# A change to a kernel

A Trainium2 kernel in raw Bass. Each change is traced through the code before it is run; then its result is given, and at the end why.

## The inputs

From the reference program:

~~~python
kernel_name = 'mk_early_fusion_d2_tok_img1024_r4_3a2726'
~~~

The reference program's inputs, by name, type and shape:

~~~text
x: float32 [16, 3, 128, 128]
txt: float32 [16, 77, 256]
L0_tok_W: float32 [256, 768]
L0_tok_b: float32 [256]
L0_attn_Wq: float32 [256, 256]
L0_attn_bq: float32 [256]
L0_attn_Wk: float32 [256, 256]
L0_attn_bk: float32 [256]
L0_attn_Wv: float32 [256, 256]
L0_attn_bv: float32 [256]
L0_attn_Wo: float32 [256, 256]
L0_attn_bo: float32 [256]
L0_ffn_gate_w: float32 [16, 256]
L0_ffn_e_bias: float32 [16]
L0_ffn_gate_proj: float32 [16, 128, 256]
L0_ffn_up_proj: float32 [16, 128, 256]
L0_ffn_down_proj: float32 [16, 256, 128]
L0_ffn_shared_gate_w: float32 [128, 256]
L0_ffn_shared_up_w: float32 [128, 256]
L0_ffn_shared_down_w: float32 [256, 128]
L1_attn_Wv: float32 [256, 256]
L1_attn_bv: float32 [256]
L1_attn_Wo: float32 [256, 256]
L1_attn_bo: float32 [256]
L1_ffn_w_gate: float32 [1024, 256]
L1_ffn_w_up: float32 [1024, 256]
L1_ffn_w_down: float32 [256, 1024]
~~~

## The kernel

This version passes the check below. Parts that the changes do not touch are left out, as marked.

~~~python
from contextlib import ExitStack
import numpy as np
import concourse.bass as bass
from concourse import mybir
ALU = mybir.AluOpType
ACT = mybir.ActivationFunctionType
AX = mybir.AxisListType
F32 = mybir.dt.float32
BF16 = mybir.dt.bfloat16
F16 = mybir.dt.float16
U32 = mybir.dt.uint32
P = 128
D = 256
KT = D // P
IMAGES = 16
PATCHES = 64
TEXT = 77
SEQ = PATCHES + TEXT
ROWS = IMAGES * SEQ
TILES = -(-ROWS // P)
PADDED = TILES * P
EMB_K = 768 // P
EMB_TILES = IMAGES * PATCHES // P
PAIR = 2
PASSES = TILES // PAIR
HEADS = 16
DH = D // HEADS
HH = HEADS // KT
REM = SEQ - P
HR = HH * REM
VC = 3 * DH + 1
# ... lines 32 to 34 left out
EXPERTS = 16
BRANCHES = EXPERTS + 1
INTER = 128
GROUPS = 4
TOPK = 4
CHUNK = 3 * P
CHUNKS = PADDED // CHUNK
# ... lines 42 to 45 left out
LN_EPS = 1e-5
LOWEST = -3.0e38
def for_each(eng, count, body):
    body(0)
    with eng.Fori(1, count) as i:
        body(i)
def steps(eng, step, peeled, lag):
    for tau in range(PAIR * peeled):
        step(tau, tau % PAIR)
    if peeled < PASSES:
        with eng.Fori(peeled, PASSES) as i:
            for u in range(PAIR):
                step(PAIR * i + u, u)
    for tau in range(TILES, TILES + lag):
        step(tau, tau % PAIR)
def exists(t):
    return not isinstance(t, int) or 0 <= t < TILES
def reuses(t, slots=PAIR):
    return not isinstance(t, int) or t >= slots
def is_first(i):
    return isinstance(i, int) and i == 0
class Chain:
    def __init__(self, eng, semaphore):
        self.eng, self.semaphore, self.base, self.n, self.per_pass = eng, semaphore, 0, 0, 0
# ... lines 70 to 74 left out
    def link(self, instruction):
        instruction.then_inc(self.semaphore, 1)
        self.n += 1
        self.eng.wait_ge(self.semaphore, self.base + self.n)
def fusion_kernel(nc, patches_t, txt, w_emb_t, b_emb, w_qkv, b_qkv, w_o0, b_o0, w_gate_t, e_bias,
# ... lines 80 to 82 left out
    with ctx:
        def sb(name, shape, dt=F32):
            return ctx.enter_context(nc.sbuf_tensor(name, shape, dt))
        def sem(name):
            return nc.alloc_semaphore(name=name)
# ... lines 88 to 90 left out
        v_dram = dram("v_dram", [PADDED, HEADS * VC], BF16)
        o_dram = dram("o_dram", [PADDED, D])
        h = sb("h", [P, TILES, D])
        qT = sb("qT", [P, KT, PADDED])
        kT = sb("kT", [P, KT, PADDED])
        stats = sb("stats", [P, TILES, 6])
        mean_var = sb("mean_var", [P, TILES, 2])
        rstd = sb("rstd", [P, TILES])
        shift = sb("shift", [P, TILES])
        expo = sb("expo", [P, TILES])
        ident = sb("ident", [P, P])
# ... lines 102 to 107 stand in the diff
        wgate_sb = sb("wgate_sb", [P, KT, EXPERTS])
        bqkv_sb = sb("bqkv_sb", [P, 3 * D])
# ... lines 110 to 112 left out
        ebias_sb = sb("ebias_sb", [P, EXPERTS])
        ffn_up_q = sb("ffn_up_q", [P, KT, 2 * INNER], BF16)
        ffn_down_q = sb("ffn_down_q", [P, IB, D], BF16)
        w_scale = sb("w_scale", [P, 3])
        cos_sb = sb("cos_sb", [P, TILES, 2 * DH])
        sin_sb = sb("sin_sb", [P, TILES, 2 * DH])
# ... lines 119 to 124 stand in the diff
        moe_up = BRANCHES * 2 * INTER
        region = sb("region", [P, 18600])
# ... lines 127 to 156 left out
        bank = [ctx.enter_context(nc.psum_tensor(f"bank{n}", [P, BANK], F32)) for n in range(8)]
        def col(t, n=1):
            return lambda x: x[:, bass.ds(t, 1), :].rearrange("p a c -> p (a c)")
        def tile_cols(x, t):
            return x[:, :, bass.ds(P * t, P)]
        def embed_phase():
# ... lines 163 to 182 left out
            with nc.Block() as block:
                @block.sync
                def _(sp):
# ... lines 186 to 192 left out
                    def body(i):
# ... lines 194 to 198 left out
                        for u in range(PAIR):
                            t = PAIR * i + u
                            sp.wait_ge(s_add, t + 1)
                            for j in range(2):
                                dst = h0_dram[bass.ds(SEQ * (2 * t + j), PATCHES), :]
                                sp.dma_start(dst, xn[PATCHES * j:PATCHES * (j + 1), u, :]).then_inc(s_st[u], 16)
                    for_each(sp, EMB_TILES // PAIR, body)
                    for u in range(PAIR):
                        sp.wait_ge(s_st[u], 16 * 2 * EMB_TILES // PAIR)
# ... lines 208 to 210 left out
                @block.gpsimd
                def _(pool):
# ... lines 213 to 219 stand in the diff
                    pool.dma_start(o_dram[ROWS:PADDED, :], zero[0:pad, :]).then_inc(s_pad, 16)
# ... lines 221 to 227 stand in the diff
                        act.dma_start(dst, src).then_inc(s_late, 16)
                    raw_up = ffn_raw[:, 0:KT * 2 * INNER].rearrange("p (k c) -> p k c", k=KT)
# ... lines 230 to 248 left out
                def _(pe):
                    pe.wait_ge(s_const, 16 * n_const)
                    def body(i):
                        for u in range(PAIR):
                            t = PAIR * i + u
                            pe.wait_ge(s_patch[u], 16 * i + 16)
                            if not is_first(i):
                                pe.wait_ge(s_add, t - 1)
                            for k in range(EMB_K):
                                mm = nc.tensor.matmul(bank[u][:, 0:D], patch[u][:, k, :], w_emb[:, k, :],
# ... lines 259 to 265 stand in the diff
                def _(dve):
                    dve.wait_ge(s_const, 16 * n_const)
                    def body(i):
                        for u in range(PAIR):
                            t = PAIR * i + u
                            dve.wait_ge(s_mm, t + 1)
                            if not is_first(i):
                                dve.wait_ge(s_st[u], 32 * i)
                            nc.vector.tensor_tensor(xn[:, u, :], bank[u][:, 0:D], bemb_sb[:, :], ALU.add).then_inc(s_add, 1)
# ... lines 275 to 290 left out
                    for g, (raw, q) in enumerate(parts):
                        chain.link(nc.vector.tensor_scalar(raw, raw, inverse[:, g:g + 1], ROUND, ALU.mult, ALU.add))
                        chain.link(nc.vector.tensor_scalar(raw, raw, ROUND, 1.0, ALU.subtract, ALU.min))
# ... lines 294 to 315 stand in the diff
            with nc.Block() as block:
                @block.vector
                def _(dve):
# ... lines 319 to 326 stand in the diff
                    raise_power(pool, 0, TILES, s_var, 1, s_rstd)
        def project_phase(layer):
            n = f"p{layer}_"
            s_xn, s_tx, s_xT = sem(n + "xn"), sem(n + "tx"), sem(n + "xT")
            s_qk, s_v = sem(n + "qk"), sem(n + "v")
            s_qkb, s_vb = sem(n + "qkb"), sem(n + "vb")
# ... lines 333 to 339 stand in the diff
            qk_rot = work[:, :, 4 * D:6 * D]
            v = work[:, :, 6 * D:7 * D]
            v_res = work[:, :, 7 * D:8 * D]
            w = wqkv_sb if layer == 0 else wv1_sb
            bias = bqkv_sb if layer == 0 else bv1_sb
# ... lines 345 to 351 stand in the diff
                return x.rearrange("p (h c) -> p h c", c=DH)
# ... lines 353 to 358 stand in the diff
                            if layer == 0:
                                pool.wait_ge(s_qkb, t + 1)
# ... lines 361 to 365 left out
                                c = c.unsqueeze(2).broadcast_to([P, 2, HEADS, DH])
                                nc.gpsimd.tensor_tensor(o, x, c, ALU.mult).then_inc(s_cos, 1)
# ... lines 368 to 380 stand in the diff
                    def step(tau, u):
                        t = tau
                        if exists(t):
                            if reuses(t):
                                act.wait_ge(s_tx, t - 1)
                            nc.scalar.activation(xn[:, u, :], col(t)(h), ACT.Identity, bias=shift[:, bass.ds(t, 1)],
                                                 scale=rstd[:, bass.ds(t, 1)]).then_inc(s_xn, 1)
                        t = tau - 1
                        if exists(t):
                            act.wait_ge(s_tx, t + 1)
                            if reuses(t):
                                act.wait_ge(s_v, t - 1)
                            nc.scalar.activation(xT[:, 1 - u, :], bank[1 - u][:, 0:D], ACT.Copy).then_inc(s_xT, 1)
# ... lines 394 to 406 stand in the diff
                                nc.scalar.activation(tile_cols(qT, t), src[:, 0:KT], ACT.Copy)
                                nc.scalar.activation(tile_cols(kT, t), src[:, KT:2 * KT], ACT.Copy).then_inc(s_qT, 1)
                            else:
                                nc.scalar.activation(tile_cols(qT, t), src, ACT.Copy, scale=0.5).then_inc(s_qT, 1)
                    steps(act, step, PEELED, TURN)
                @block.tensor
                def _(pe):
                    def step(tau, u):
# ... lines 415 to 448 left out
                def _(dve):
                    def step(tau, u):
# ... lines 451 to 467 left out
                        if exists(t):
                            if layer == 0:
# ... lines 470 to 472 left out
                                nc.vector.tensor_tensor(qk[:, u, :], bank[4 + u][:, :], bias[:, 0:2 * D], ALU.add).then_inc(s_qkb, 1)
# ... lines 474 to 477 left out
                                    dve.wait_ge(s_tq, t - 1)
                            nc.vector.tensor_tensor(v[:, u, :], bank[2 + u][:, 0:D], bias[:, qk_cols:qk_cols + D], ALU.add).then_inc(s_vb, 1)
# ... lines 480 to 493 stand in the diff
            s_zero = sem(n + "zero")
            s_ld = [sem(n + f"ld{u}") for u in range(PAIR)]
# ... lines 496 to 507 left out
            s_chain, s_pchain = sem(n + "chain"), sem(n + "pchain")
            s_st = [sem(n + f"st{u}") for u in range(PAIR)]
# ... lines 510 to 538 left out
                    def body(i, last=False):
                        for u in range(PAIR):
                            b = PAIR * i + u
                            sp.wait_ge(s_r, b + 1)
                            if not last:
                                load(b + PAIR, u)
                            store(b, u)
# ... lines 546 to 591 left out
                    def body(i, last=False):
                        for u in range(PAIR):
                            last_keys(PAIR * i + u, u, is_first(i))
                            if not last:
                                masks(PAIR * i + PAIR + u, u, False)
                        for u in range(PAIR):
                            b = PAIR * i + u
                            last_rows(b, u, is_first(i), 2 * b)
# ... lines 600 to 809 left out
        def output_phase(layer):
            n = f"o{layer}_"
            slots = 2 * PAIR
# ... lines 813 to 819 stand in the diff
                @block.sync
                def _(sp):
                    def load(t, slot):
                        sp.dma_start(o_in[:, slot, :], o_dram[bass.ds(P * t, P), :]).then_inc(s_ld[slot], 16)
                    for t in range(slots):
                        load(t, t)
                    if layer == 0:
                        sp.dma_start(gu_sb, w_gu_t.rearrange("(k p) e c -> p k e c", p=P)).then_inc(s_moe, 16)
                        sp.dma_start(down_sb, w_down_t).then_inc(s_moe, 16)
# ... lines 829 to 831 left out
                            load(slots * i + u, u)
# ... lines 833 to 840 stand in the diff
                        t = tau
                        if exists(t):
                            nc.gpsimd.tensor_tensor(col(t)(h), col(t)(h), bo_sb[layer][:, :], ALU.add).then_inc(s_bias, 1)
                        t = tau - LAG + 1
                        if exists(t):
                            raise_power(pool, t, 1, s_var, t + 1, s_rstd)
                    steps(pool, step, 3, LAG)
                @block.tensor
                def _(pe):
                    def turn(t, u, slot, loaded):
                        pe.wait_ge(s_ld[slot], loaded)
                        if reuses(t):
                            pe.wait_ge(s_T, t - 1)
                        for k in range(KT):
                            mm = nc.tensor.transpose(bank[u][:, P * k:P * (k + 1)], o_in[:, slot, P * k:P * (k + 1)], ident[:, :])
                        mm.then_inc(s_t, 1)
# ... lines 857 to 878 left out
                def _(act):
                    def body(i):
                        for u in range(PAIR):
                            t = PAIR * i + u
                            act.wait_ge(s_t, t + 1)
                            if not is_first(i):
                                act.wait_ge(s_mm, t - 1)
                            nc.scalar.activation(xT[:, u, :], bank[u][:, 0:D], ACT.Copy).then_inc(s_T, 1)
                    for_each(act, PASSES, body)
                @block.vector
                def _(dve):
                    def step(tau, u):
                        t = tau
                        if exists(t):
# ... lines 893 to 1020 stand in the diff
                        tt(a2, four[:, :, 0:2], four[:, :, 2:4], ALU.max)
                        chain.link(tt(b2, four[:, :, 0:2], four[:, :, 2:4], ALU.min))
                        tt(top1, a2[:, :, 0], a2[:, :, 1], ALU.max)
                        tt(mid, a2[:, :, 0], a2[:, :, 1], ALU.min)
# ... lines 1025 to 1073 stand in the diff
            s_silu, s_prod, s_in, s_dn, s_y = (sem("m_" + x) for x in ("silu", "prod", "in", "dn", "y"))
            s_st, s_mv, s_var, s_rstd, s_shift = (sem("m_" + x) for x in ("stats", "mv", "var", "rstd", "shift"))
# ... lines 1076 to 1079 left out
            with nc.Block() as block:
                @block.gpsimd
                def _(pool):
                    sel0 = select[:, :, :]
                    pool.memset(sel0, 0.0).then_inc(s_sel, 1)
                    for a in range(3):
                        pool.wait_ge(s_sel, a + 1)
                        pool.affine_select(out=sel0, in_=sel0, compare_op=ALU.not_equal, fill=1.0, base=-EXPERTS * a,
                                           pattern=[[-1, EXPERTS], [0, P]], channel_multiplier=1).then_inc(s_sel, 1)
                    def powers(c):
                        raise_power(pool, 3 * c, 3, s_var, c + 1, s_rstd)
                    for_each(pool, CHUNKS, powers)
# ... lines 1092 to 1097 stand in the diff
                            e, n = order[s], BRANCHES * c + s
                            if e < EXPERTS:
# ... lines 1100 to 1127 left out
                def _(act):
                    def body(c):
                        for s in range(BRANCHES):
                            n = BRANCHES * c + s
                            act.wait_ge(s_g, n + 1)
                            if not (is_first(c) and s < 2):
                                act.wait_ge(s_prod, n - 1)
                            nc.scalar.activation(silu[:, s % 2, :], bank[s % 2][:, 0:CHUNK], ACT.Silu).then_inc(s_silu, 1)
                    for_each(act, CHUNKS, body)
                @block.vector
                def _(dve):
                    def body(c):
                        for s in range(BRANCHES):
# ... lines 1141 to 1152 left out
                            dve.wait_ge(s_wb, EXPERTS * c + s)
                            if not (is_first(c) and s < 2):
                                dve.wait_ge(s_dn, n - 1)
                            nc.vector.tensor_tensor(inter[:, s % 2, :], prod[:, s % 2, :], bank[4][:, 0:CHUNK], ALU.mult).then_inc(s_in, 1)
                        dve.wait_ge(s_dn, BRANCHES * c + BRANCHES)
                        for j in range(3):
                            t = 3 * c + j
                            nc.vector.tensor_tensor(col(t)(h), bank[5 + j][:, 0:D], col(t)(h), ALU.add).then_inc(s_y, 1)
# ... lines 1161 to 1172 stand in the diff
            s = {x: sem("f_" + x) for x in names}
            s_chain, s_sc, s_round = (sem("f_" + x) for x in ("chain", "sc", "round"))
            s_st = [sem(f"f_st{u}") for u in range(PAIR)]
            at = [0]
            def cut(n):
                at[0] += n
                return region[:, at[0] - n:at[0]]
            x_all = cut(TILES * D).rearrange("p (t c) -> p t c", c=D)
            q1 = cut(TILES * D // 2).bitcast(BF16).rearrange("p (t c) -> p t c", c=D)
            q1T = cut(TILES * D // 2).bitcast(BF16).rearrange("p (t c) -> p t c", c=D)
# ... lines 1183 to 1189 stand in the diff
            q2 = work[:, 0, INNER:2 * INNER].bitcast(BF16).rearrange("p (u c) -> p u c", u=PAIR)
            prod = work[:, 1, :].rearrange("p (u c) -> p u c", u=PAIR)
            BATCH = TILES // 3
            batches = TILES // BATCH
            LAG = 3
            PEELED = 3
            with nc.Block() as block:
                @block.gpsimd
                def _(pool):
                    pool.memset(round_c, ROUND).then_inc(s_round, 1)
                @block.sync
                def _(sp):
                    def body(i):
                        for u in range(PAIR):
                            t = PAIR * i + u
                            sp.wait_ge(s["out"], t + 1)
                            sp.dma_start(out[bass.ds(P * t, P), :], res[:, u, :]).then_inc(s_st[u], 16)
# ... lines 1207 to 1216 left out
                def _(act):
# ... lines 1218 to 1223 left out
                    def batch(c):
                        act.wait_ge(s_sc, c + 1)
                        for j in range(BATCH):
                            t = BATCH * c + j
                            nc.scalar.activation(col(t)(x_all), col(t)(x_all), ACT.Identity, bias=round_c,
                                                 scale=inv1[:, bass.ds(t, 1)]).then_inc(s["r1"], 1)
# ... lines 1230 to 1233 left out
                    def step(tau, u):
                        if exists(tau):
                            for b in range(2):
                                act.wait_ge(s[f"g{b}"], tau + 1)
# ... lines 1238 to 1244 stand in the diff
                            x = prod[:, 1 - u, :]
                            nc.scalar.activation(x, x, ACT.Identity, bias=round_c, scale=inv2[:, bass.ds(t, 1)]).then_inc(s["r2"], 1)
                        t = tau - 2
                        if exists(t):
# ... lines 1249 to 1251 left out
                            src = bank[5][:, :].bitcast(BF16).rearrange("p (k r) -> p k r", r=P)
# ... lines 1253 to 1255 left out
                def _(pe):
                    def turn(c):
# ... lines 1258 to 1299 left out
                def _(dve):
                    chain = Chain(dve, s_chain)
                    V = nc.vector
                    base = chain.n
                    links = [0]
                    def scales(c):
                        chain.n, chain.base = 0, base + c * links[0]
                        for j in range(BATCH):
                            t = BATCH * c + j
                            V.tensor_scalar(col(t)(x_all), col(t)(h), rstd[:, bass.ds(t, 1)], shift[:, bass.ds(t, 1)],
                                            ALU.mult, ALU.add).then_inc(s["xn"], 1)
                        dve.wait_ge(s["xn"], BATCH * c + BATCH)
                        a, d, inv = (x[:, bass.ds(BATCH * c, BATCH)] for x in (amax, step1, inv1))
                        chain.link(V.tensor_reduce(a, x_all[:, bass.ds(BATCH * c, BATCH), :], AX.X, ALU.max, apply_absolute_value=True))
                        chain.link(V.tensor_scalar(a, a, 1e-5, None, ALU.max))
                        V.tensor_scalar(d, a, 1.0 / 127.0, None, ALU.mult)
# ... lines 1316 to 1321 stand in the diff
                        for j in range(BATCH):
                            t = BATCH * c + j
                            dve.wait_ge(s["r1"], t + 1)
                            V.tensor_scalar(col(t)(q1), col(t)(x_all), ROUND, 127.0, ALU.subtract, ALU.min).then_inc(s["q1"], 1)
# ... lines 1326 to 1336 left out
                    def step(tau, u):
# ... lines 1338 to 1386 left out
    iota = np.tile(np.arange(EXPERTS, dtype=np.float32), (P, 1))
# ... lines 1388 to 1429 left out
~~~

## The check

Each version is built for the chip and then run in the instruction-level simulator with its race detector on. The run must end, and the outputs must be finite and agree with the reference within bounds. A version can fail by a data race, a semaphore race, a deadlock, NaN or inf, wrong values, a read of memory that it has not written, or a refusal by the build. The simulator fills memory that was never written with NaN and refuses most reads of bytes that still belong to an earlier tile.

## Change 1, to the kernel above

~~~diff
--- before.py
+++ after.py
@@ -102,6 +102,7 @@
         ident_bf = sb("ident_bf", [P, P], BF16)
         iota = sb("iota", [P, EXPERTS])
         ones = sb("ones", [P, P])
+        carrier = sb("carrier", [P, 4])
         wqkv_sb = sb("wqkv_sb", [P, KT, 3 * D])
         wo_sb = [sb(f"wo{n}_sb", [P, KT, D]) for n in range(2)]
         wv1_sb = sb("wv1_sb", [P, KT, D])
@@ -119,6 +120,7 @@
         mask_sb = sb("mask_sb", [P, HH])
         rmask_sb = sb("rmask_sb", [HR, HH])
         rmask_bf = sb("rmask_bf", [HR, HH], BF16)
+        s_moe = nc.alloc_semaphore(name="moe")
         xn = sb("xn", [P, PAIR, D])
         xT = sb("xT", [P, PAIR, D])
         work = sb("work", [P, PAIR, 2 * INNER])
@@ -213,7 +215,6 @@
                     pool.memset(zero, 0.0).then_inc(s_zero, 1)
                     pool.memset(ones[:, :], 1.0).then_inc(s_ones, 1)
                     pool.memset(expo[:, :], -0.5).then_inc(s_ones, 1)
-                    pool.memset(v_out[:, :, :], 1.0).then_inc(s_ones, 1)
                     pool.wait_ge(s_zero, 1)
                     pad = PADDED - ROWS
                     pool.dma_start(h0_dram[ROWS:PADDED, :], zero[0:pad, :]).then_inc(s_pad, 16)
@@ -221,7 +222,7 @@
                     rows = h0_dram[0:ROWS, :].rearrange("(b s) c -> b s c", s=SEQ)
                     pool.dma_start(rows[:, PATCHES:SEQ, :], txt).then_inc(s_pad, 16)
                     pool.wait_ge(s_pad, 16 * 3)
-                    pool.wait_ge(s_ones, 3)
+                    pool.wait_ge(s_ones, 2)
                 @block.scalar
                 def _(act):
                     def up(dst, src):
@@ -259,7 +260,7 @@
                                                       start=(k == 0), stop=(k == EMB_K - 1))
                             mm.then_inc(s_mm, 1)
                     for_each(pe, EMB_TILES // PAIR, body)
-                    pe.wait_ge(s_ones, 3)
+                    pe.wait_ge(s_ones, 2)
                     pe.wait_ge(s_sum, 1)
                     nc.tensor.matmul(bank[2][:, 0:3], ones[:, :], abs_sum, start=True, stop=True).then_inc(s_tot, 1)
                 @block.vector
@@ -294,22 +295,25 @@
                         chain.link(nc.vector.tensor_scalar(q, raw, -1.0, None, ALU.max))
         xT_patch = qT[:, :, 0:PAIR * EMB_K * P // KT].rearrange("p k (a r) -> p k a r", r=P)
         v_zero = kT[:, 0, 0:D]
-        v_out = sb("v_out", [P, PAIR, HEADS * VC], BF16)
-        def means(dve, t, n, ready, count, done):
+        v_all = region[:, 0:TILES * HEADS * VC // 2].bitcast(BF16).rearrange("p (t c) -> p t c", t=TILES)
+        def carry(k=0):
+            nc.vector.tensor_copy(carrier[:, k:k + 1], ones[:, 0:1])
+        def means(dve, slot, n, ready, count, done):
             dve.wait_ge(ready, count)
-            for j in range(n):
-                last = nc.vector.bn_aggr(col(t + j)(mean_var), col(t + j)(stats))
+            carry(3)
+            for j in range(slot, slot + n):
+                last = nc.vector.bn_aggr(mean_var[:, j, :], stats[:, j, :])
             last.then_inc(done, 1)
-        def variances(dve, t, n, ready, count, done):
+        def variances(dve, t, slot, n, ready, count, done):
             dve.wait_ge(ready, count)
-            nc.vector.tensor_scalar(rstd[:, bass.ds(t, n)], mean_var[:, bass.ds(t, n), 1], LN_EPS, None, ALU.add).then_inc(done, 1)
+            nc.vector.tensor_scalar(rstd[:, bass.ds(t, n)], mean_var[:, slot:slot + n, 1], LN_EPS, None, ALU.add).then_inc(done, 1)
         def raise_power(pool, t, n, ready, count, done):
             pool.wait_ge(ready, count)
             r = rstd[:, bass.ds(t, n)]
             nc.gpsimd.tensor_tensor(r, r, expo[:, 0:n], ALU.pow).then_inc(done, 1)
-        def shifts(dve, t, n, ready, count, done):
+        def shifts(dve, t, slot, n, ready, count, done):
             dve.wait_ge(ready, count)
-            nc.vector.scalar_tensor_tensor(shift[:, bass.ds(t, n)], mean_var[:, bass.ds(t, n), 0], -1.0, rstd[:, bass.ds(t, n)],
+            nc.vector.scalar_tensor_tensor(shift[:, bass.ds(t, n)], mean_var[:, slot:slot + n, 0], -1.0, rstd[:, bass.ds(t, n)],
                                            ALU.mult, ALU.mult).then_inc(done, 1)
         def stats_phase():
             s_st, s_mv, s_var, s_rstd, s_shift = (sem("st_" + x) for x in ("stats", "mv", "var", "rstd", "shift"))
@@ -319,8 +323,8 @@
                     for t in range(TILES):
                         nc.vector.bn_stats(stats[:, t, :], h[:, t, :]).then_inc(s_st, 1)
                     means(dve, 0, TILES, s_st, TILES, s_mv)
-                    variances(dve, 0, TILES, s_mv, 1, s_var)
-                    shifts(dve, 0, TILES, s_rstd, 1, s_shift)
+                    variances(dve, 0, 0, TILES, s_mv, 1, s_var)
+                    shifts(dve, 0, 0, TILES, s_rstd, 1, s_shift)
                     dve.wait_ge(s_shift, 1)
                 @block.gpsimd
                 def _(pool):
@@ -333,7 +337,7 @@
             s_cos, s_sin, s_rot = sem(n + "cos"), sem(n + "sin"), sem(n + "rot")
             s_tq, s_qT = sem(n + "tq"), sem(n + "qT")
             s_v0, s_r1, s_v1, s_v2 = sem(n + "v0"), sem(n + "r1"), sem(n + "v1"), sem(n + "v2")
-            s_st = [sem(n + f"st{u}") for u in range(PAIR)]
+            s_one, s_st = sem(n + "one"), sem(n + "st")
             qk_cols = 2 * D if layer == 0 else 0
             qk = work[:, :, 0:2 * D]
             qk_cos = work[:, :, 2 * D:4 * D]
@@ -345,7 +349,8 @@
             turned = qk_rot if layer == 0 else v
             turns = 4 if layer == 0 else 2
             s_turned = s_rot if layer == 0 else s_vb
-            v_parts = [v_out[:, u, :].rearrange("p (h c) -> p h c", c=VC) for u in range(PAIR)]
+            def v_parts(t):
+                return col(t)(v_all).rearrange("p (h c) -> p h c", c=VC)
             PRODUCT, ROTATE, TURN = 2, 3, 4
             PEELED = 3
             def heads(x):
@@ -353,6 +358,8 @@
             with nc.Block() as block:
                 @block.gpsimd
                 def _(pool):
+                    columns = v_all.rearrange("p t (h c) -> p (t h) c", c=VC)
+                    pool.memset(columns[:, :, VC - 1:VC], 1.0).then_inc(s_one, 1)
                     def step(tau, u):
                         t = tau - ROTATE
                         if exists(t):
@@ -368,13 +375,13 @@
                             pool.wait_ge(s_v0, t + 1)
                             if reuses(t):
                                 pool.wait_ge(s_v2, t - 1)
-                            nc.gpsimd.tensor_tensor(heads(v_res[:, 1 - u, :]), heads(v[:, 1 - u, :]), v_parts[1 - u][:, :, 0:DH],
+                            nc.gpsimd.tensor_tensor(heads(v_res[:, 1 - u, :]), heads(v[:, 1 - u, :]), v_parts(t)[:, :, 0:DH],
                                                     ALU.subtract).then_inc(s_r1, 1)
                         t = tau - TURN
                         if exists(t):
                             pool.wait_ge(s_v1, t + 1)
-                            nc.gpsimd.tensor_tensor(v_parts[u][:, :, 2 * DH:3 * DH], heads(v_res[:, u, :]),
-                                                    v_parts[u][:, :, DH:2 * DH], ALU.subtract).then_inc(s_v2, 1)
+                            nc.gpsimd.tensor_tensor(v_parts(t)[:, :, 2 * DH:3 * DH], heads(v_res[:, u, :]),
+                                                    v_parts(t)[:, :, DH:2 * DH], ALU.subtract).then_inc(s_v2, 1)
                     steps(pool, step, PEELED, TURN)
                 @block.scalar
                 def _(act):
@@ -394,13 +401,11 @@
                         t = tau - ROTATE
                         if exists(t):
                             act.wait_ge(s_vb, t + 1)
-                            if reuses(t):
-                                act.wait_ge(s_st[1 - u], (16 // PAIR) * (t - (1 - u)))
-                            nc.scalar.activation(v_parts[1 - u][:, :, 0:DH], heads(v[:, 1 - u, :]), ACT.Copy).then_inc(s_v0, 1)
+                            nc.scalar.activation(v_parts(t)[:, :, 0:DH], heads(v[:, 1 - u, :]), ACT.Copy).then_inc(s_v0, 1)
                         t = tau - TURN
                         if exists(t):
                             act.wait_ge(s_r1, t + 1)
-                            nc.scalar.activation(v_parts[u][:, :, DH:2 * DH], heads(v_res[:, u, :]), ACT.Copy).then_inc(s_v1, 1)
+                            nc.scalar.activation(v_parts(t)[:, :, DH:2 * DH], heads(v_res[:, u, :]), ACT.Copy).then_inc(s_v1, 1)
                             act.wait_ge(s_tq, t + 1)
                             src = bank[6 + u][:, 0:turns * P].rearrange("p (k q) -> p k q", q=P)
                             if layer == 0:
@@ -480,14 +485,13 @@
                     steps(dve, step, PEELED, TURN)
                 @block.sync
                 def _(sp):
+                    sp.wait_ge(s_one, 1)
                     def body(i):
-                        for u in range(PAIR):
-                            t = PAIR * i + u
-                            sp.wait_ge(s_v2, t + 1)
-                            sp.dma_start(v_dram[bass.ds(P * t, P), :], v_out[:, u, :]).then_inc(s_st[u], 16)
+                        sp.wait_ge(s_v2, PAIR * i + PAIR)
+                        dst = v_dram[bass.ds(PAIR * P * i, PAIR * P), :].rearrange("(u p) c -> p u c", p=P)
+                        sp.dma_start(dst, v_all[:, bass.ds(PAIR * i, PAIR), :]).then_inc(s_st, 16)
                     for_each(sp, PASSES, body)
-                    for u in range(PAIR):
-                        sp.wait_ge(s_st[u], 16 * PASSES)
+                    sp.wait_ge(s_st, 16 * PASSES)
         def attention_phase(layer):
             n = f"a{layer}_"
             keys = kT if layer == 0 else qT
@@ -813,7 +817,6 @@
             s_ld = [sem(n + f"ld{u}") for u in range(slots)]
             s_t, s_T, s_mm, s_bias, s_add = (sem(n + x) for x in ("t", "T", "mm", "bias", "add"))
             s_st, s_mv, s_var, s_rstd, s_shift = (sem(n + x) for x in ("stats", "mv", "var", "rstd", "shift"))
-            s_moe = sem(n + "moe")
             o_in = work[:, 0, 0:slots * D].rearrange("p (u c) -> p u c", u=slots)
             LAG = 4
             with nc.Block() as block:
@@ -833,8 +836,6 @@
                     for t in range(TILES // slots * slots, TILES):
                         sp.wait_ge(s_t, t - slots + 1)
                         load(t, t % slots)
-                    if layer == 0:
-                        sp.wait_ge(s_moe, 32)
                 @block.gpsimd
                 def _(pool):
                     def step(tau, u):
@@ -893,128 +894,137 @@
                             dve.wait_ge(s_mm, t + 1)
                             dve.wait_ge(s_bias, t + 1)
                             nc.vector.tensor_tensor(col(t)(h), bank[2 + u][:, 0:D], col(t)(h), ALU.add).then_inc(s_add, 1)
+                        t = tau - 4
+                        if exists(t):
+                            shifts(dve, t, u, 1, s_rstd, t + 1, s_shift)
+                        t = tau - 3
+                        if exists(t):
+                            variances(dve, t, 1 - u, 1, s_mv, t + 1, s_var)
+                        t = tau - 2
+                        if exists(t):
+                            if reuses(t):
+                                dve.wait_ge(s_shift, t - 1)
+                            means(dve, u, 1, s_st, t + 1, s_mv)
                         t = tau - 1
                         if exists(t):
                             dve.wait_ge(s_add, t + 1)
-                            nc.vector.bn_stats(col(t)(stats), col(t)(h)).then_inc(s_st, 1)
-                        t = tau - 2
-                        if exists(t):
-                            means(dve, t, 1, s_st, t + 1, s_mv)
-                        t = tau - 3
-                        if exists(t):
-                            variances(dve, t, 1, s_mv, t + 1, s_var)
-                        t = tau - 4
-                        if exists(t):
-                            shifts(dve, t, 1, s_rstd, t + 1, s_shift)
+                            carry()
+                            nc.vector.bn_stats(stats[:, 1 - u, :], col(t)(h)).then_inc(s_st, 1)
                     steps(dve, step, 3, LAG)
                     dve.wait_ge(s_shift, TILES)
         w_rows = sb("w_rows", [P, PADDED], BF16)
-        w3 = sb("w3", [P, PAIR, P], BF16)
-        group_pad = sb("group_pad", [P, PAIR, 8])
         def route_phase():
             s_chain = sem("r_chain")
+            s_zero = sem("r_zero")
             s_xn, s_tx, s_xT, s_res = sem("r_xn"), sem("r_tx"), sem("r_xT"), sem("r_res")
             s_mm, s_sig, s_w, s_tw, s_wT = (sem("r_" + x) for x in ("mm", "sig", "w", "tw", "wT"))
-            sc = work[:, 0, 0:2048]
-            at = [0]
+            at = [KT * moe_up + BRANCHES * D]
             def cut(n):
-                a = at[0]
                 at[0] += n
-                return sc[:, a:a + n]
-            scores = cut(PAIR * EXPERTS)
-            choice = cut(PAIR * EXPERTS)
-            hi2 = cut(PAIR * GROUPS * 2)
-            lo2 = cut(PAIR * GROUPS * 2)
-            top1, mid, low = cut(PAIR * GROUPS), cut(PAIR * GROUPS), cut(PAIR * GROUPS)
-            gval = cut(PAIR * 8).rearrange("p (t k) -> p t k", t=PAIR)
-            gidx = cut(PAIR * 8).bitcast(U32).rearrange("p (t k) -> p t k", t=PAIR)
-            ghot = cut(PAIR * GROUPS * 2).rearrange("p (t g k) -> p t g k", t=PAIR, k=2)
-            gmask = cut(PAIR * GROUPS)
-            kept = cut(PAIR * EXPERTS)
-            kval = cut(PAIR * 8).rearrange("p (t k) -> p t k", t=PAIR)
-            kidx = cut(PAIR * 8).bitcast(U32).rearrange("p (t k) -> p t k", t=PAIR)
-            khot = cut(PAIR * EXPERTS * TOPK).rearrange("p (t e k) -> p t e k", t=PAIR, k=TOPK)
-            chosen = cut(PAIR * EXPERTS)
-            weight = cut(PAIR * EXPERTS)
-            den = cut(PAIR)
-            rest = cut(PAIR * EXPERTS)
-            carrier = cut(1)
-            w_part = w3[:, :, 0:3 * EXPERTS].rearrange("p t (a e) -> p t a e", a=3)
+                return region[:, at[0] - n:at[0]]
+            BATCH = TILES // 3
+            batches = TILES // BATCH
+            PEELED, LAG = 2, 2
+            scores_all = cut(TILES * EXPERTS)
+            w3 = cut(TILES * P // 2).bitcast(BF16).rearrange("p (t c) -> p t c", t=TILES)
+            choice = cut(BATCH * EXPERTS)
+            hi2 = cut(BATCH * GROUPS * 2)
+            lo2 = cut(BATCH * GROUPS * 2)
+            top1, mid, low = cut(BATCH * GROUPS), cut(BATCH * GROUPS), cut(BATCH * GROUPS)
+            group_pad = cut(BATCH * 8).rearrange("p (t k) -> p t k", t=BATCH)
+            gval = cut(BATCH * 8).rearrange("p (t k) -> p t k", t=BATCH)
+            gidx = cut(BATCH * 8).bitcast(U32).rearrange("p (t k) -> p t k", t=BATCH)
+            ghot = cut(BATCH * GROUPS * 2).rearrange("p (t g k) -> p t g k", t=BATCH, k=2)
+            gmask = cut(BATCH * GROUPS)
+            kept = cut(BATCH * EXPERTS)
+            kval = cut(BATCH * 8).rearrange("p (t k) -> p t k", t=BATCH)
+            kidx = cut(BATCH * 8).bitcast(U32).rearrange("p (t k) -> p t k", t=BATCH)
+            khot = cut(BATCH * EXPERTS * TOPK).rearrange("p (t e k) -> p t e k", t=BATCH, k=TOPK)
+            chosen = cut(BATCH * EXPERTS)
+            weight = cut(BATCH * EXPERTS)
+            den = cut(BATCH)
+            rest = cut(BATCH * EXPERTS)
+            assert at[0] <= 18600
             def by_tile(x):
-                return x.rearrange("p (t e) -> p t e", t=PAIR)
+                return x.rearrange("p (t e) -> p t e", t=BATCH)
             with nc.Block() as block:
+                @block.gpsimd
+                def _(pool):
+                    pool.memset(w3[:, :, :], 0.0).then_inc(s_zero, 1)
+                    pool.memset(group_pad[:, :, :], LOWEST).then_inc(s_zero, 1)
                 @block.scalar
                 def _(act):
-                    def body(i):
-                        for u in range(PAIR):
-                            t = PAIR * i + u
-                            if not is_first(i):
+                    def step(tau, u):
+                        t = tau
+                        if exists(t):
+                            if reuses(t):
                                 act.wait_ge(s_tx, t - 1)
                             nc.scalar.activation(xn[:, u, :], col(t)(h), ACT.Identity, bias=shift[:, bass.ds(t, 1)],
                                                  scale=rstd[:, bass.ds(t, 1)]).then_inc(s_xn, 1)
-                        for u in range(PAIR):
-                            t = PAIR * i + u
+                        t = tau - 1
+                        if exists(t):
                             act.wait_ge(s_tx, t + 1)
-                            if not is_first(i):
+                            if reuses(t):
                                 act.wait_ge(s_mm, t - 1)
-                            nc.scalar.activation(xT[:, u, :], bank[u][:, 0:D], ACT.Copy).then_inc(s_xT, 1)
-                            nc.scalar.activation(tile_cols(qT, t), bank[u][:, 0:D].rearrange("p (k q) -> p k q", q=P),
+                            nc.scalar.activation(xT[:, 1 - u, :], bank[1 - u][:, 0:D], ACT.Copy).then_inc(s_xT, 1)
+                            nc.scalar.activation(tile_cols(qT, t), bank[1 - u][:, 0:D].rearrange("p (k q) -> p k q", q=P),
                                                  ACT.Copy).then_inc(s_res, 1)
-                        for u in range(PAIR):
-                            t = PAIR * i + u
+                        t = tau - 2
+                        if exists(t):
                             act.wait_ge(s_mm, t + 1)
-                            if not is_first(i):
-                                act.wait_ge(s_w, i)
-                            nc.scalar.activation(scores[:, EXPERTS * u:EXPERTS * (u + 1)], bank[2 + u][:, 0:EXPERTS],
+                            nc.scalar.activation(scores_all[:, bass.ds(EXPERTS * t, EXPERTS)], bank[2 + u][:, 0:EXPERTS],
                                                  ACT.Sigmoid).then_inc(s_sig, 1)
-                        for u in range(PAIR):
-                            t = PAIR * i + u
+                    steps(act, step, PEELED, LAG)
+                    def copy_out(c):
+                        for j in range(BATCH):
+                            t = BATCH * c + j
                             act.wait_ge(s_tw, t + 1)
-                            src = bank[4 + u][:, :].bitcast(BF16)[:, 0:P]
+                            src = bank[4 + j % 2][:, :].bitcast(BF16)[:, 0:P]
                             nc.scalar.activation(w_rows[:, bass.ds(P * t, P)], src, ACT.Copy).then_inc(s_wT, 1)
-                    for_each(act, PASSES, body)
+                    for_each(act, batches, copy_out)
                 @block.tensor
                 def _(pe):
-                    def body(i):
-                        for u in range(PAIR):
-                            t = PAIR * i + u
+                    def step(tau, u):
+                        t = tau
+                        if exists(t):
                             pe.wait_ge(s_xn, t + 1)
-                            if not is_first(i):
+                            if reuses(t):
                                 pe.wait_ge(s_res, t - 1)
                             for k in range(KT):
                                 mm = nc.tensor.transpose(bank[u][:, P * k:P * (k + 1)], xn[:, u, P * k:P * (k + 1)], ident[:, :])
                             mm.then_inc(s_tx, 1)
-                        for u in range(PAIR):
-                            t = PAIR * i + u
+                        t = tau - 1
+                        if exists(t):
                             pe.wait_ge(s_xT, t + 1)
-                            if not is_first(i):
+                            if reuses(t):
                                 pe.wait_ge(s_sig, t - 1)
                             for k in range(KT):
-                                mm = nc.tensor.matmul(bank[2 + u][:, 0:EXPERTS], xT[:, u, P * k:P * (k + 1)], wgate_sb[:, k, :],
+                                mm = nc.tensor.matmul(bank[3 - u][:, 0:EXPERTS], xT[:, 1 - u, P * k:P * (k + 1)], wgate_sb[:, k, :],
                                                       start=(k == 0), stop=(k == KT - 1))
                             mm.then_inc(s_mm, 1)
-                        for u in range(PAIR):
-                            t = PAIR * i + u
-                            pe.wait_ge(s_w, i + 1)
-                            if not is_first(i):
+                    steps(pe, step, PEELED, LAG)
+                    def turn(c):
+                        for j in range(BATCH):
+                            t = BATCH * c + j
+                            pe.wait_ge(s_w, c + 1)
+                            if not (is_first(c) and j < 2):
                                 pe.wait_ge(s_wT, t - 1)
-                            nc.tensor.transpose(bank[4 + u][:, :].bitcast(BF16)[:, 0:P],
-                                                w3[:, u, :], ident_bf[:, :]).then_inc(s_tw, 1)
-                    for_each(pe, PASSES, body)
+                            nc.tensor.transpose(bank[4 + j % 2][:, :].bitcast(BF16)[:, 0:P],
+                                                w3[:, bass.ds(t, 1), :].rearrange("p a c -> p (a c)"), ident_bf[:, :]).then_inc(s_tw, 1)
+                    for_each(pe, batches, turn)
                 @block.vector
                 def _(dve):
                     chain = Chain(dve, s_chain)
-                    nc.vector.memset(w3[:, :, :], 0.0)
-                    chain.link(nc.vector.memset(group_pad[:, :, :], LOWEST))
-                    base = chain.n
+                    dve.wait_ge(s_zero, 2)
                     links = [0]
-                    def body(i):
-                        chain.n = 0
-                        chain.base = base + i * links[0]
+                    def body(c):
+                        chain.n, chain.base = 0, c * links[0]
                         V = nc.vector
                         tt = V.tensor_tensor
-                        dve.wait_ge(s_sig, PAIR * i + PAIR)
-                        eb = ebias_sb[:, :].unsqueeze(1).broadcast_to([P, PAIR, EXPERTS])
+                        scores = scores_all[:, bass.ds(BATCH * EXPERTS * c, BATCH * EXPERTS)]
+                        w_part = w3[:, bass.ds(BATCH * c, BATCH), 0:3 * EXPERTS].rearrange("p t (a e) -> p t a e", a=3)
+                        dve.wait_ge(s_sig, BATCH * c + BATCH)
+                        eb = ebias_sb[:, :].unsqueeze(1).broadcast_to([P, BATCH, EXPERTS])
                         chain.link(tt(by_tile(choice), by_tile(scores), eb, ALU.add))
                         four = choice.rearrange("p (g x) -> p g x", x=4)
                         a2, b2 = (x.rearrange("p (g x) -> p g x", x=2) for x in (hi2, lo2))
@@ -1025,49 +1035,45 @@
                         chain.link(tt(low, b2[:, :, 0], b2[:, :, 1], ALU.max))
                         chain.link(tt(mid, mid, low, ALU.max))
                         g4 = group_pad[:, :, 0:GROUPS]
-                        chain.link(tt(g4, top1.rearrange("p (t g) -> p t g", t=PAIR), mid.rearrange("p (t g) -> p t g", t=PAIR), ALU.add))
-                        V.tensor_copy(carrier, ones[:, 0:1])
-                        for u in range(PAIR):
+                        chain.link(tt(g4, top1.rearrange("p (t g) -> p t g", t=BATCH), mid.rearrange("p (t g) -> p t g", t=BATCH), ALU.add))
+                        carry()
+                        for u in range(BATCH):
                             last = V.max(gval[:, u, :], group_pad[:, u, :])
                         chain.link(last)
-                        V.tensor_copy(carrier, ones[:, 0:1])
-                        for u in range(PAIR):
+                        carry()
+                        for u in range(BATCH):
                             last = V.max_index(gidx[:, u, :], gval[:, u, :], group_pad[:, u, :])
                         chain.link(last)
-                        io = iota[:, 0:GROUPS].unsqueeze(1).unsqueeze(3).broadcast_to([P, PAIR, GROUPS, 2])
-                        ix = gidx[:, :, 0:2].unsqueeze(2).broadcast_to([P, PAIR, GROUPS, 2])
+                        io = iota[:, 0:GROUPS].unsqueeze(1).unsqueeze(3).broadcast_to([P, BATCH, GROUPS, 2])
+                        ix = gidx[:, :, 0:2].unsqueeze(2).broadcast_to([P, BATCH, GROUPS, 2])
                         chain.link(tt(ghot, io, ix, ALU.is_equal))
                         chain.link(V.tensor_reduce(gmask, ghot.rearrange("p t g k -> p (t g) k"), AX.X, ALU.add))
-                        gm = gmask.unsqueeze(2).broadcast_to([P, PAIR * GROUPS, 4])
+                        gm = gmask.unsqueeze(2).broadcast_to([P, BATCH * GROUPS, 4])
                         chain.link(tt(kept.rearrange("p (g x) -> p g x", x=4), four, gm, ALU.mult))
-                        V.tensor_copy(carrier, ones[:, 0:1])
-                        for u in range(PAIR):
+                        carry()
+                        for u in range(BATCH):
                             last = V.max(kval[:, u, :], kept[:, EXPERTS * u:EXPERTS * (u + 1)])
                         chain.link(last)
-                        V.tensor_copy(carrier, ones[:, 0:1])
-                        for u in range(PAIR):
+                        carry()
+                        for u in range(BATCH):
                             last = V.max_index(kidx[:, u, :], kval[:, u, :], kept[:, EXPERTS * u:EXPERTS * (u + 1)])
                         chain.link(last)
-                        io = iota[:, :].unsqueeze(2).broadcast_to([P, EXPERTS, TOPK])
-                        for u in range(PAIR):
-                            ix = kidx[:, u, 0:TOPK].unsqueeze(1).broadcast_to([P, EXPERTS, TOPK])
-                            last = tt(khot[:, u], io, ix, ALU.is_equal)
-                        chain.link(last)
+                        io = iota[:, :].unsqueeze(1).unsqueeze(3).broadcast_to([P, BATCH, EXPERTS, TOPK])
+                        ix = kidx[:, :, 0:TOPK].unsqueeze(2).broadcast_to([P, BATCH, EXPERTS, TOPK])
+                        chain.link(tt(khot, io, ix, ALU.is_equal))
                         chain.link(V.tensor_reduce(chosen, khot.rearrange("p t e k -> p (t e) k"), AX.X, ALU.add))
                         chain.link(tt(weight, scores, chosen, ALU.mult))
                         chain.link(V.tensor_reduce(den, by_tile(weight), AX.X, ALU.add))
                         chain.link(V.tensor_scalar(den, den, 1e-20, None, ALU.add))
                         chain.link(V.reciprocal(den, den))
                         chain.link(V.tensor_scalar(den, den, 2.5, None, ALU.mult))
-                        chain.link(tt(by_tile(weight), by_tile(weight), den.unsqueeze(2).broadcast_to([P, PAIR, EXPERTS]), ALU.mult))
-                        if not is_first(i):
-                            dve.wait_ge(s_tw, PAIR * i)
+                        chain.link(tt(by_tile(weight), by_tile(weight), den.unsqueeze(2).broadcast_to([P, BATCH, EXPERTS]), ALU.mult))
                         chain.link(V.tensor_copy(w_part[:, :, 0, :], by_tile(weight)))
                         chain.link(tt(by_tile(rest), by_tile(weight), w_part[:, :, 0, :], ALU.subtract))
                         chain.link(V.tensor_copy(w_part[:, :, 1, :], by_tile(rest)))
                         tt(w_part[:, :, 2, :], by_tile(rest), w_part[:, :, 1, :], ALU.subtract).then_inc(s_w, 1)
                         links[0] = links[0] or chain.n
-                    for_each(dve, PASSES, body)
+                    for_each(dve, batches, body)
         select = sb("select", [P, EXPERTS, P], BF16)
         def expert_phase():
             s_sel, s_g, s_u, s_wb = sem("m_sel"), sem("m_g"), sem("m_u"), sem("m_wb")
@@ -1092,6 +1098,7 @@
                 @block.tensor
                 def _(pe):
                     pe.wait_ge(s_sel, 4)
+                    pe.wait_ge(s_moe, 32)
                     def body(c):
                         x = [qT[:, k, bass.ds(CHUNK * c, CHUNK)] for k in range(KT)]
                         def up(s):
@@ -1161,12 +1168,15 @@
                         for j in range(3):
                             t = 3 * c + j
                             dve.wait_ge(s_y, t + 1)
-                            nc.vector.bn_stats(col(t)(stats), col(t)(h)).then_inc(s_st, 1)
-                        means(dve, 3 * c, 3, s_st, 3 * c + 3, s_mv)
-                        variances(dve, 3 * c, 3, s_mv, c + 1, s_var)
+                            carry(j)
+                            nc.vector.bn_stats(stats[:, j, :], col(t)(h)).then_inc(s_st, 1)
+                        if not is_first(c):
+                            dve.wait_ge(s_shift, c)
+                        means(dve, 0, 3, s_st, 3 * c + 3, s_mv)
+                        variances(dve, 3 * c, 0, 3, s_mv, c + 1, s_var)
+                        shifts(dve, 3 * c, 0, 3, s_rstd, c + 1, s_shift)
                     for_each(dve, CHUNKS, body)
-                    shifts(dve, 0, TILES, s_rstd, CHUNKS, s_shift)
-                    dve.wait_ge(s_shift, 1)
+                    dve.wait_ge(s_shift, CHUNKS)
         def ffn_phase():
             names = ("xn", "r1", "q1", "t1", "q1T", "g0", "u0", "sl0", "p0", "g1", "u1", "sl1", "p1", "sc2", "r2", "q2", "t2",
                      "q2T", "dn", "out")
@@ -1183,7 +1193,7 @@
             q2T = cut(PAIR * INNER // 2).bitcast(BF16).rearrange("p (u k r) -> p u k r", u=PAIR, r=P)
             res = cut(PAIR * D).rearrange("p (u c) -> p u c", u=PAIR)
             amax, step1, inv1 = cut(TILES), cut(TILES), cut(TILES)
-            sc1 = cut(TILES * 2).rearrange("p (t g) -> p t g", g=2)
+            sc1 = cut(TILES * 3).rearrange("p (t g) -> p t g", g=3)
             amax2, inv2, sc2 = cut(TILES), cut(TILES), cut(TILES)
             round_c = cut(1)
             silu = work[:, 0, 0:INNER].rearrange("p (b c) -> p b c", b=2)
@@ -1238,7 +1248,7 @@
                                 if reuses(tau, 1):
                                     act.wait_ge(s[f"p{b}"], tau)
                                 nc.scalar.activation(silu[:, b, :], bank[2 * b][:, :], ACT.Silu,
-                                                     scale=sc1[:, bass.ds(tau, 1), 0]).then_inc(s[f"sl{b}"], 1)
+                                                     scale=sc1[:, bass.ds(tau, 1), 2 * b]).then_inc(s[f"sl{b}"], 1)
                         t = tau - 1
                         if exists(t):
                             act.wait_ge(s["sc2"], t + 1)
@@ -1316,6 +1326,7 @@
                         chain.link(V.reciprocal(inv, a))
                         V.tensor_scalar(sc1[:, bass.ds(BATCH * c, BATCH), 0], d, w_scale[:, 0:1], None, ALU.mult)
                         V.tensor_scalar(sc1[:, bass.ds(BATCH * c, BATCH), 1], d, w_scale[:, 1:2], None, ALU.mult)
+                        V.tensor_scalar(sc1[:, bass.ds(BATCH * c, BATCH), 2], d, w_scale[:, 0:1], None, ALU.mult)
                         V.tensor_scalar(inv, inv, 127.0, None, ALU.mult).then_inc(s_sc, 1)
                         links[0] = links[0] or chain.n
                     def quantised(c):
~~~

### Trace

1. Hunks in order.
- `carrier` [P,4] and `carry(k)`, a DVE copy from `ones`.
- `s_moe` allocated globally; its wait moves from the output phase's SP to the expert phase's PE.
- `v_out` memset removed, `s_ones` waits 3 → 2.
- `v_all` in `region`, 18 tiles; `means`, `variances`, `shifts` take a static `slot`.
- Project: `s_one`, single `s_st`, ones-column memset, one store per pair.
- Output: DVE steps reordered, `stats`/`mean_var` in two slots.
- Route: scratch in `region`, BATCH = 6, banks 0–5, `s_zero`.
- Expert: `stats` slots 0..2, `shifts` per chunk.
- FFN: `sc1` gets a third column.

2. Constants. ROWS = 2256, TILES = 18, PASSES = 9, CHUNKS = 6, VC = 49. `v_all` takes 18·784/2 = 7056 floats of 18600. `moe_up` = 4352, so route scratch starts at 8704 + 4352 = 13056. Cuts: 288 + 1152 + 96 + 48 + 48 + 72 + 48·3 + 48 + 24 + 96 + 48·2 + 384 + 96 + 96 + 6 + 96 = 2790, ending at 15846 ≤ 18600. SBUF loses `v_out`, `w3`, `group_pad` and gains 16 bytes. Two memsets still increment `s_ones`, matching both waits for 2.

3. `carrier` writes. Every `carry` is a DVE write. Does anything order two writes to the same column?
- Output step: `means` waits on `s_st`, then `carry(3)`; later a wait on `s_add`, `carry(0)`, then `bn_stats` incrementing `s_st`. Successive `carry(0)`: step tau+1's `means` waits `s_st ≥ tau`, which is the `bn_stats` of tile tau−1, issued after step tau's `carry(0)`. Successive `carry(3)`: that same `bn_stats` follows step tau's `carry(3)`. At tau = 1→2 the wait is `s_st ≥ 1`, covered.
- Tail: tau = 18 has `means(16)` and `bn_stats(17)`; tau = 19 has `means(17)` waiting `s_st ≥ 18`, a later instruction than the previous `carry(3)`.
- Expert: columns 0, 1, 2, 3 are distinct in a chunk; `shifts` waits `s_rstd ≥ c+1`, produced through `variances`, after all four.
- Route: a `chain.link` separates each pair.
The Trainium skill's page "PSUM — Partial Sum Buffer" calls the DVE queue strict FIFO and says attached increments fire on completion. That covers an earlier instruction only if completion follows that order, as the groups ending in `last.then_inc` also need.

4. Output slots. Tile t = tau−1 writes `stats[:, 1-u]`, slot t%2; `means` at t = tau−2 reads slot u = t%2; `variances` at tau−3 uses 1−u; `shifts` at tau−4 uses u. All parities agree.
Does `bn_stats(t)` overwrite `stats` slot t%2 before `bn_aggr(t−2)` has read it? `bn_stats(t)` is in step t+1, `means(t−2)` in step t. In step t+1, `variances(t−2)` waits `s_mv ≥ t−1`, earlier in the step. Closed.
Does `means(t)` overwrite `mean_var` under readers of t−2? It waits `s_shift ≥ t−1`; `shifts(t−2)` is earlier in the same step t+2 and followed `s_rstd ≥ t−1`, hence `variances(t−2)`. For t = 2, tau = 4: wait 1, incremented just above.
Deadlock? Pool step tau: `raise_power(tau−3)` needs `s_var ≥ tau−2`, DVE step tau, which first needs `s_bias ≥ tau+1` (issued earlier in pool step tau) and `s_rstd ≥ tau−3` (pool step tau−1). No cycle. With 3 peeled passes, symbolic tau ≥ 6 gives t ≥ 2. Final `s_shift` = 18.

5. Project, `v_all`. The pool memset writes column 48 of each head: 288 single bf16 elements per partition, element-aligned. ACT and pool write columns 0:16, 16:32, 32:48, disjoint from it, and pool reads only 0:16 and 16:32. SP waits `s_one ≥ 1` and `s_v2 ≥ 2i+2`; `s_v2(t)` follows `s_v1`, `s_r1`, `s_v0`, so all 49 columns are written. The removed `s_st[1-u]` wait guarded slot reuse, and each tile now owns its bytes. The memset repeats per layer, so the column is rewritten after other uses of `region`.
Shared `s_st`: several stores may be in flight, but the only wait is 16·9 = 144, the full total, which needs every increment. The destination view `(u p) c -> p u c` is on the DRAM side; the SBUF side keeps partitions in dim 0. The order across blocks against other `region` users and the phase order are left out.

6. `s_moe`. The loads of `gu_sb`, `down_sb` stay in flight past the output block. PE waits 32, the full count, before its first matmul. Their definitions (lines 127 to 156) are left out; the route offset 13056 equals their float size 8704 + 4352, so route scratch starts beyond a placement at offset 0. The route phase otherwise touches, among others, `xn`, `xT`, `qT`, `w_rows`, none printed as part of `region`. Layer 1's `v_all` over 0:7056 comes after the expert PE's wait, provided the experts run between the layers; that order is unprinted.

7. Route pipeline. ACT step tau: `xn(tau)` waits `s_tx ≥ tau−1`; copies of tau−1 wait `s_tx ≥ tau`, `s_mm ≥ tau−2`; sigmoid(tau−2) waits `s_mm ≥ tau−1`. PE step tau: transpose waits `s_xn ≥ tau+1`, `s_res ≥ tau−1`; matmul(tau−1) waits `s_xT ≥ tau`, `s_sig ≥ tau−2` (ACT step tau−1). All are satisfiable. The matmul bank is 3−u = 2 + t%2; sigmoid reads 2+u = 2 + t%2. PEELED = 2: symbolic tau ≥ 4, t−1 ≥ 1. PE's tail: tau = 18 does matmul(17), tau = 19 nothing. `s_res(t−2)` is the second reader of `bank[u]`, after the `xT` copy.

8. Route batches. DVE waits `s_zero ≥ 2` (both memsets, full count) and `s_sig ≥ 6c+6`: 6, 12, 18. `chain.base = c·links`: body 0 sets `links`, c = 1 starts there. Scratch reuse: batch c's last `tt` reads `rest` and is not linked; batch c+1 rewrites `rest` only after many links on later instructions. The removed waits `s_w ≥ i` and `s_tw` guarded `scores` and `w3` reuse; both are now per tile. PE `turn` waits `s_w ≥ c+1` and `s_wT ≥ t−1`; 6c is even, so j%2 = t%2 and bank 4 + t%2 is free. `w3` columns 48:128 are zeroed. The `khot` operation has three free dims, like `ghot`. The register-offset `w_part` view has three free dims; `w3` becomes a register-offset transpose input from SBUF. The Trainium skill does not say how the builder limits these, so this remains a build risk.

9. Expert. `bn_stats` slot j of chunk c+1 against `bn_aggr` of chunk c: `variances` waited `s_mv ≥ c+1`. `mean_var` overwrite waits `s_shift ≥ c`. `shifts` waits `s_rstd ≥ c+1`; pool `powers(c)` needs only `s_var ≥ c+1`. Final `s_shift` = 6.

10. FFN. `sc1` column 2b is 0 or 2, both `d·w_scale[0]`, so values are unchanged; column 2 is written before the instruction incrementing `s_sc`. The cut grows by 18 floats. The total needs INNER, which is unprinted. Readers of column 1 are left out; the index stays 1.

11. Weighing. No printed line yields a certain fault. The riskiest new access is `bn_aggr` rewriting `mean_var` slot u, closed by `dve.wait_ge(s_shift, t - 1)`; next is the `stats` slot reuse, closed by the `s_mv` wait in `variances`. Residual risks are the unawaited weight loads across blocks and a build refusal over register-offset operands. The forecast is a pass.

Verdict before the run: it passes the check (chance of passing: 62 in 100).

### Result

The version passed the check.

## Why change 1 passed

A near version failed with a data race:

~~~text
RaceCondition: Single-core race (core 0)
WRITE(mean_var) without proper synchronization with prior op READ(mean_var) which is DVE instruction #534, but this WRITE is only synchronized with DVE instructions through #532.
Prior Instruction I-3446 : DVE TensorScalarPtr wait:S[o0_rstd]>=1 out=[dt.float32@shift_set:[[18, 128], [1, 1]]] in=[dt.float32@mean_var_set:[[36, 128], [2, 1]], -1, dt.float32@rstd_set:[[18, 128], [1, 1]]] op0=AluOpType.mult reverse0=False op1=AluOpType.mult reverse1=False apply_transpose=False is_tensor_scalar_addr=False is_scalar_tensor_tensor=True is_tensor_tensor_scan=False negate_second_output=False  update:S[o0_shift]++1
[cut]
~~~

From that version to this one (the hunks that bear on the fault; 5 others are left out):

~~~diff
--- before.py
+++ after.py
@@ -899,8 +903,11 @@
                         t = tau - 2
                         if exists(t):
+                            if reuses(t):
+                                dve.wait_ge(s_shift, t - 1)
                             means(dve, u, 1, s_st, t + 1, s_mv)
                         t = tau - 1
                         if exists(t):
                             dve.wait_ge(s_add, t + 1)
+                            carry()
                             nc.vector.bn_stats(stats[:, 1 - u, :], col(t)(h)).then_inc(s_st, 1)
                     steps(dve, step, 3, LAG)
@@ -1163,5 +1169,8 @@
                             t = 3 * c + j
                             dve.wait_ge(s_y, t + 1)
+                            carry(j)
                             nc.vector.bn_stats(stats[:, j, :], col(t)(h)).then_inc(s_st, 1)
+                        if not is_first(c):
+                            dve.wait_ge(s_shift, c)
                         means(dve, 0, 3, s_st, 3 * c + 3, s_mv)
                         variances(dve, 3 * c, 0, 3, s_mv, c + 1, s_var)
~~~

The riskiest place is the output phase's DVE `step`. There `mean_var`, written per tile before the change, now has two slots: `means(dve, u, 1, ...)` for tile t rewrites slot t%2, which `shifts` for tile t−2 reads earlier in the same step.

The line that keeps it right is `dve.wait_ge(s_shift, t - 1)` under `reuses(t)`. At tau = 4, `shifts` of tile 0 raises `s_shift` to 1, and `means` of tile 2 waits for 1.

The near version lacked this wait. Its message names the reader: I-3446, waiting `S[o0_rstd]>=1`, reading `mean_var`, updating `S[o0_shift]`, which is `shifts` of tile 0 in layer 0's output phase. The writer's line is cut from the message. In the printed code only `bn_aggr` writes `mean_var`, and the next write to slot 0 after that read is the one for tile 2. It was synchronized through #532, while the read is #534. `means` waits only on `s_st`, raised by a `bn_stats` of the previous step.

The deciding rule comes from the message: a DVE write after a DVE read of the same bytes needs a wait or an explicit drain covering that read, and queue order does not count. The Trainium skill's page "VectorE: DVE Perf Modes" measures this hazard for read-after-write only; harm on a chip is not run. The expert phase gains the same guard, `dve.wait_ge(s_shift, c)`; its removal alone is not run.

The trace in hindsight. Step 4 decided it: `dve.wait_ge(s_shift, t - 1)` closes the `mean_var` reuse, checked at t = 2, tau = 4. Step 9 found the expert counterpart.

Steps 5, 6 and 10 rested on left-out lines: phase order, the placement of `gu_sb` and `down_sb`, `INNER`, and the readers of `sc1` column 1. Step 3 assumed that a wait on a later DVE instruction covers earlier ones; the message's "through #532" counts that way.

The pass settles, for the build and simulator only, the register-offset `w3` and `w_part` operands, the weight loads in flight across blocks, and the FFN space.

To carry over. When a per-tile buffer is cut to a few reused slots, check each rewrite of a slot for a semaphore wait that covers the previous tile's last reader, even when reader and writer are both DVE instructions in program order.
